# A change to a kernel

A Trainium2 kernel in Tile for eight cores. Each change is traced through the code before it is run; then its result is given, and at the end why.

## The inputs

From the reference program:

~~~python
kernel_name = 'mk_adj_resnorm_d2_adj_r2_54c998'
~~~

The reference program's inputs, by name, type and shape, before any split over the cores:

~~~text
x: bfloat16 [8, 2048, 128]
adj: bfloat16 [8, 2048, 2048]
L0_gnn_W: bfloat16 [128, 128]
L0_gnn_a: bfloat16 [128, 1]
L0_gnn_ln_g: bfloat16 [128]
L0_gnn_ln_b: bfloat16 [128]
L0_gnn_W1: bfloat16 [128, 128]
L0_gnn_b1: bfloat16 [128]
L0_gnn_W2: bfloat16 [128, 128]
L0_gnn_b2: bfloat16 [128]
L0_gnn_W3: bfloat16 [128, 128]
L0_gnn_b3: bfloat16 [128]
L1_gnn_W_proj: bfloat16 [128, 128]
L1_gnn_a_w: bfloat16 [1, 65]
L1_gnn_bias: bfloat16 [128]
~~~

## The kernel

This version passes the check below.

~~~python
import concourse.bass as bass
from concourse import mybir
from concourse.bass import MemoryType
from concourse.masks import make_identity
BF = mybir.dt.bfloat16
F32 = mybir.dt.float32
A = mybir.AluOpType
AF = mybir.ActivationFunctionType
AX = mybir.AxisListType
N = 2048
F = 128
NT = 16
H = 4
CT = 8
EPS = 1e-5
def input_shard_spec():
    b = ("core_a", "core_b", "hbm")
    return {"x": (b, None, None), "adj": (b, None, None)}
def kernel(tc, ins, outs):
    nc = tc.nc
    V, S, G, T = nc.vector, nc.scalar, nc.gpsimd, nc.tensor
    x = ins["x"][0]
    adj = ins["adj"][0]
    out = outs[0]
    nc.scalar.preload_act_table_set("natural_log_exp_and_others")
    import contextlib
    from collections import deque
    ET = mybir.EngineType
    with contextlib.ExitStack() as st:
        const = st.enter_context(tc.tile_pool(name="const", bufs=1))
        zp = st.enter_context(tc.tile_pool(name="zp", bufs=1, space=MemoryType.PSUM))
        ap_ = st.enter_context(tc.tile_pool(name="ap", bufs=1, space=MemoryType.PSUM))
        strm = st.enter_context(tc.tile_pool(name="strm", bufs=2))
        pc0 = st.enter_context(tc.tile_pool(name="pc0", bufs=1))
        wk = st.enter_context(tc.tile_pool(name="wk", bufs=1))
        dram = st.enter_context(tc.tile_pool(name="dram", bufs=1, space=MemoryType.DRAM))
        l0cm = tc.tile_pool(name="l0", bufs=1)
        l0 = l0cm.__enter__()
        def zt(k, shape, dt):
            return zp.tile(shape, dt, name=f"z{k}", tag=f"z{k}")
        def acct(shape, dt):
            return ap_.tile(shape, dt, name="acc", tag="acc")
        ms = tc.manual_schedule(engines={ET.PE, ET.Activation, ET.DVE, ET.Pool, ET.SP})
        st.enter_context(ms)
        def load(name, ap, shape, pool=const, eng=nc.scalar):
            t = pool.tile(shape, BF, name=name)
            eng.dma_start(out=t[:], in_=ap)
            return t
        aw = ins["L1_gnn_a_w"]
        xs = l0.tile([128, NT, F], BF, name="xs")
        blk = l0.tile([128, NT, 64], BF, name="blk")
        xsrc = x.rearrange("(t p) f -> p t f", p=128)
        nc.sync.dma_start(out=xs[:, 0:8], in_=xsrc[:, 0:8])
        W_ = load("W_", ins["L0_gnn_W"][:, :], [128, 128], l0)
        a_ = load("a_", ins["L0_gnn_a"][:, :], [128, 1], l0)
        weh = load("weh", aw[0, 64:65].partition_broadcast(128), [128, 1], l0)
        for hf in range(2):
            src = bass.AP(adj.tensor, adj.offset + hf * (64 * N + 64), [[N, 64], [128 * N + 128, NT], [1, 64]])
            nc.sync.dma_start(out=blk[64 * hf:64 * hf + 64], in_=src)
        nc.sync.dma_start(out=xs[:, 8:16], in_=xsrc[:, 8:16])
        ads = {}
        def adload(i):
            ads[i] = strm.tile([128, N], BF, name="ad", tag="ad", bufs=2)
            nc.sync.dma_start(out=ads[i][:], in_=adj[i * 128:(i + 1) * 128, :])
        adload(0)
        W1 = load("W1", ins["L0_gnn_W1"][:, :], [128, 128], l0)
        W2 = load("W2", ins["L0_gnn_W2"][:, :], [128, 128], l0)
        W3 = load("W3", ins["L0_gnn_W3"][:, :], [128, 128], l0)
        adload(1)
        idt = const.tile([128, 128], BF, name="idt")
        make_identity(nc, idt[:])
        Wp = load("Wp", ins["L1_gnn_W_proj"][:, :], [128, 128], l0, nc.gpsimd)
        wlr = l0.tile([128, 2], BF, name="wlr")
        for k in range(2):
            nc.gpsimd.dma_start(out=wlr[:, k:k + 1], in_=bass.AP(aw[0, 0:64].tensor, aw[0, 0:64].offset + 32 * k, [[0, 4], [1, 32], [1, 1]]))
        b1h = load("b1h", ins["L0_gnn_b1"][:].unsqueeze(1), [128, 1], l0, nc.gpsimd)
        b2h = load("b2h", ins["L0_gnn_b2"][:].unsqueeze(1), [128, 1], l0, nc.gpsimd)
        b3r = load("b3r", ins["L0_gnn_b3"][:].unsqueeze(0), [1, 128], l0, nc.gpsimd)
        lnb = load("lnb", ins["L0_gnn_ln_b"][:].partition_broadcast(128), [128, 128], l0, nc.gpsimd)
        lng = load("lng", ins["L0_gnn_ln_g"][:].partition_broadcast(128), [128, 128], l0, nc.gpsimd)
        bia = load("bia", ins["L1_gnn_bias"][:].partition_broadcast(128), [128, 128], const, nc.gpsimd)
        LR = l0.tile([128, 8], BF, name="LR")
        V.memset(LR[:], 0.0)
        ones1 = const.tile([1, 128], BF, name="ones1")
        V.memset(ones1[:], 1.0)
        zero = const.tile([128, 264], BF, name="zero")
        V.memset(zero[:], 0.0)
        epsc = const.tile([128, 1], F32, name="epsc")
        V.memset(epsc[:], EPS)
        w08 = const.tile([128, 1], F32, name="w08")
        w02 = const.tile([128, 1], F32, name="w02")
        wpen = const.tile([128, 1], F32, name="wpen")
        HT = 8
        Pbs = [l0.tile([128, HT, 128], BF, name=f"Pb{k}") for k in range(2)]
        V.memset(Pbs[0][:], 0.0)
        V.memset(Pbs[1][:], 0.0)
        warm = zt(0, [128, 1024], F32)
        for k in range(24):
            T.matmul(warm[:, (k % 2) * 512:(k % 2) * 512 + 264], zero[:, 0:128], zero[:], start=True, stop=True)
        x1 = const.tile([128, NT, F], BF, name="x1")
        g = const.tile([128, NT, H, 33], BF, name="g")
        g2 = const.tile([128, NT, H, 33], BF, name="g2")
        cc = const.tile([128, NT, H], F32, name="cc")
        ncc = const.tile([128, NT, H], F32, name="ncc")
        el = const.tile([128, NT, H], F32, name="el")
        U = [pc0.tile([128, N], BF, name=f"U{i}") for i in range(CT)]
        AT = [None, None]
        AT[0] = pc0.tile([128, NT, 1024], BF, name="AT0")
        def prep_u(i):
            S.activation(U[i][:], ads[i][:], AF.Exp, scale=w08[:, 0:1])
        adm = {}
        def prep_m(i, eng):
            pen = strm.tile([128, N], BF, name="pen", tag="pen", bufs=2)
            V.tensor_scalar(pen[:], ads[i][:], 1e-5, wpen[:, 0:1], A.is_le, A.mult)
            eng.tensor_tensor(pen[:], ads[i][:], pen[:], A.add)
            adm[i] = pen
        def prep_t(i, k):
            c, t = divmod(i, CT)
            pt = zt(k, [128, NT, 128], BF)
            for j in range(NT):
                T.transpose(pt[:, j, :], adm[i][:, j * 128:(j + 1) * 128], idt[:])
            S.activation(AT[c][:, :, t * 128:(t + 1) * 128], pt[:], AF.Exp, scale=w02[:, 0:1])
        def rstd_of(mv, nt, pool, nm):
            lnv = pool.tile([128, nt], F32, name=nm + "l", tag=nm + "l")
            S.activation(lnv[:], mv[:, :, 1], AF.Ln, bias=epsc[:, 0:1])
            r = pool.tile([128, nt], F32, name=nm + "r", tag=nm + "r")
            S.activation(r[:], lnv[:], AF.Exp, scale=-0.5)
            return r
        b1 = const.tile([128, 1], F32, name="b1")
        b2 = const.tile([128, 1], F32, name="b2")
        WT = l0.tile([128, 128], BF, name="WT")
        WpT = l0.tile([128, 128], BF, name="WpT")
        sm = l0.tile([128, 16], BF, name="sm")
        xb = l0.tile([128, NT, F], BF, name="xb")
        def setup_a():
            V.tensor_scalar(w08[:], weh[:], 0.8, None, A.mult)
            V.tensor_scalar(w02[:], weh[:], 0.2, None, A.mult)
            V.tensor_scalar(wpen[:], weh[:], -1e36, None, A.mult)
            wT_ps = zt(2, [128, 128], BF)
            T.transpose(wT_ps[:], W_[:], idt[:])
            V.tensor_copy(WT[:], wT_ps[:])
            sm_ps = zt(2, [128, 16], F32)
            T.matmul(sm_ps[:, 0:1], WT[:], a_[:], start=True, stop=True)
            V.tensor_copy(sm[:, 0:1], sm_ps[:, 0:1])
        def setup_b():
            V.tensor_copy(b1[:], b1h[:])
            V.tensor_copy(b2[:], b2h[:])
            for h in range(H):
                q = slice(32 * h, 32 * h + 32)
                V.tensor_copy(LR[q, h:h + 5:4], wlr[q, :])
            wpT_ps = zt(2, [128, 128], BF)
            T.transpose(wpT_ps[:], Wp[:], idt[:])
            V.tensor_copy(WpT[:], wpT_ps[:])
            sm_ps = zt(2, [128, 16], F32)
            T.matmul(sm_ps[:, 1:9], Wp[:], LR[:], start=True, stop=True)
            V.tensor_copy(sm[:, 1:9], sm_ps[:, 1:9])
        def l0_half(hv):
            t0 = hv * HT
            ts = slice(t0, t0 + HT)
            def lt(shape, dt, nm):
                return l0.tile(shape, dt, name=f"{nm}_{hv}")
            xT_ps = zt(hv, [128, HT, 128], BF)
            for t in range(HT):
                T.transpose(xT_ps[:, t, :], xs[:, t0 + t, :], idt[:])
            xT = lt([128, HT, 128], BF, "xT")
            V.tensor_copy(xT[:], xT_ps[:])
            yield
            e_ps = acct([128, 1024], F32)
            for t in range(HT):
                T.matmul(e_ps[:, t:t + 1], xT[:, t, :], sm[:, 0:1], start=True, stop=True)
            e = lt([128, HT], F32, "e")
            e0 = lt([128, HT], F32, "e0")
            V.tensor_copy(e0[:], e_ps[:, 0:HT])
            V.scalar_tensor_tensor(e[:], e0[:], 0.2, e0[:], A.mult, A.max)
            wh_ps = zt(hv, [128, HT, 128], F32)
            for t in range(HT):
                T.matmul(wh_ps[:, t, :], xT[:, t, :], W_[:], start=True, stop=True)
            Wh = lt([128, HT, 128], BF, "Wh")
            S.activation(Wh[:], wh_ps[:], AF.Copy)
            yield
            lg = lt([128, HT, 64], F32, "lg")
            V.tensor_tensor(lg[:], blk[:, ts, :], e[:].unsqueeze(2).to_broadcast([128, HT, 64]), A.mult)
            mx = lt([128, HT], F32, "mx")
            V.tensor_reduce(mx[:], lg[:], AX.X, A.max)
            V.tensor_tensor(lg[:], lg[:], mx[:].unsqueeze(2).to_broadcast([128, HT, 64]), A.subtract)
            pe = lt([128, HT, 64], BF, "pe")
            S.activation(pe[:], lg[:], AF.Exp)
            yield
            sme = lt([128, HT], F32, "sme")
            V.tensor_reduce(sme[:], pe[:], AX.X, A.add)
            rs = lt([128, HT], F32, "rs")
            V.reciprocal(rs[:], sme[:])
            Pb = Pbs[hv]
            for hf in range(2):
                q = slice(64 * hf, 64 * hf + 64)
                V.tensor_tensor(Pb[q, :, q], pe[q], rs[q].unsqueeze(2).to_broadcast([64, HT, 64]), A.mult)
            PT_ps = zt(hv, [128, HT, 128], BF)
            for t in range(HT):
                T.transpose(PT_ps[:, t, :], Pb[:, t, :], idt[:])
            yield
            PT = lt([128, HT, 128], BF, "PT")
            V.tensor_copy(PT[:], PT_ps[:])
            oT_ps = zt(hv, [128, HT, 128], F32)
            for t in range(HT):
                T.matmul(oT_ps[:, t, :], Wh[:, t, :], PT[:, t, :], start=True, stop=True)
            oT = lt([128, 1024], BF, "oT")
            S.activation(oT[:], oT_ps[:].rearrange("p a b -> p (a b)"), AF.Copy)
            yield
            prev = oT
            for nm, W, b in (("y1", W1, b1), ("y2", W2, b2)):
                yp = zt(hv, [128, 1024], F32)
                for k in range(2):
                    T.matmul(yp[:, k * 512:(k + 1) * 512], W[:], prev[:, k * 512:(k + 1) * 512], start=True, stop=True)
                y = lt([128, 1024], BF, nm)
                S.activation(y[:], yp[:], AF.Identity, bias=b[:, 0:1])
                yield
                y01 = l0.tile([128, 1024], BF, name="y01", tag="y01", bufs=2)
                V.tensor_scalar(y01[:], y[:], 0.01, None, A.mult)
                V.tensor_tensor(y[:], y[:], y01[:], A.max)
                prev = y
            zz = zt(hv, [128, HT, 128], F32)
            for t in range(HT):
                T.matmul(zz[:, t, :], PT[:, t, :], Wh[:, t, :], start=True, stop=False)
                T.matmul(zz[:, t, :], ones1[:], b3r[:], start=False, stop=False)
                T.matmul(zz[:, t, :], prev[:, t * 128:(t + 1) * 128], W3[:], start=False, stop=True)
            yield
            st6 = lt([128, HT, 6], F32, "st6")
            mv = lt([128, HT, 2], F32, "mv")
            for t in range(HT):
                V.bn_stats(st6[:, t, :], zz[:, t, :])
            for t in range(HT):
                V.bn_aggr(mv[:, t, :], st6[:, t, :])
            r = rstd_of(mv, HT, l0, f"ra{hv}")
            yield
            zn = lt([128, HT, 128], BF, "zn")
            for t in range(HT):
                V.tensor_scalar(zn[:, t, :], zz[:, t, :], mv[:, t, 0:1], r[:, t:t + 1], A.subtract, A.mult)
            V.tensor_tensor(zn[:], zn[:], lng[:].unsqueeze(1).to_broadcast([128, HT, 128]), A.mult)
            V.tensor_tensor(zn[:], zn[:], xb[:, ts, :], A.add)
            yield
            st6 = lt([128, HT, 6], F32, "st6b")
            mv = lt([128, HT, 2], F32, "mvb")
            for t in range(HT):
                V.bn_stats(st6[:, t, :], zn[:, t, :])
            for t in range(HT):
                V.bn_aggr(mv[:, t, :], st6[:, t, :])
            r = rstd_of(mv, HT, l0, f"rb{hv}")
            yield
            for t in range(HT):
                V.tensor_scalar(x1[:, t0 + t, :], zn[:, t, :], mv[:, t, 0:1], r[:, t:t + 1], A.subtract, A.mult)
            xT_ps = zt(hv, [128, HT, 128], BF)
            for t in range(HT):
                T.transpose(xT_ps[:, t, :], x1[:, t0 + t, :], idt[:])
            yield
            x1T = lt([128, HT, 128], BF, "x1T")
            V.tensor_copy(x1T[:], xT_ps[:])
            s_ps = acct([128, 1024], F32)
            for t in range(HT):
                T.matmul(s_ps[:, t * 8:t * 8 + 8], x1T[:, t, :], sm[:, 1:9], start=True, stop=True)
            sv = s_ps[:, 0:HT * 8].rearrange("p (t k) -> p t k", k=8)
            h_ps = zt(hv, [128, HT, H, 32], F32)
            for t in range(HT):
                T.matmul(h_ps[:, t].rearrange("p h d -> p (h d)"), x1T[:, t, :], WpT[:], start=True, stop=True)
            S.activation(el[:, ts, :], sv[:, :, 0:4], AF.Exp, scale=0.8)
            es = lt([128, HT, H], F32, "es")
            S.activation(es[:], sv[:, :, 4:8], AF.Exp)
            S.activation(cc[:, ts, :], sv[:, :, 4:8], AF.Exp, scale=-0.8)
            es2 = lt([128, HT, H], F32, "es2")
            S.activation(es2[:], sv[:, :, 4:8], AF.Exp, scale=0.2)
            yield
            if hv == 0:
                mkD(0, 0)
            V.tensor_scalar(ncc[:, ts, :], cc[:, ts, :], -1.0, None, A.mult)
            V.tensor_copy(g[:, ts, :, 32], es[:])
            V.tensor_copy(g2[:, ts, :, 32], es2[:])
            V.tensor_tensor(g[:, ts, :, 0:32], h_ps[:], es[:].unsqueeze(3).to_broadcast([128, HT, H, 32]), A.mult)
            V.tensor_tensor(g2[:, ts, :, 0:32], h_ps[:], es2[:].unsqueeze(3).to_broadcast([128, HT, H, 32]), A.mult)
        Ds = {}
        def mkD(c, pr, part=None):
            if part is None:
                part = range(CT)
            if (c, pr) not in Ds:
                Ds[c, pr] = wk.tile([128, CT, 2, 128], BF, name="D", tag="D", bufs=2)
            for t in part:
                for hh in range(2):
                    h = pr * 2 + hh
                    V.tensor_scalar(Ds[c, pr][:, t, hh, :], idt[:], el[:, c * CT + t, h:h + 1], None, A.mult)
        gens = [l0_half(0), l0_half(1)]
        def L(hv):
            return lambda: next(gens[hv], None)
        def M(i, eng):
            return lambda: prep_m(i, eng)
        def PU(i):
            return lambda: prep_u(i)
        def PT_(i):
            return lambda: prep_t(i, 2)
        def AL(i):
            return lambda: adload(i)
        def XB():
            G.tensor_tensor(xb[:], xs[:], lnb[:].unsqueeze(1).to_broadcast([128, NT, F]), A.add)
        a, b = L(0), L(1)
        for f in (setup_a, a, PU(0), M(0, G), a, b, setup_b, a, PU(1), M(1, G), b, PT_(0), AL(2), a, b,
                  a, PT_(1), AL(3), PU(2), M(2, G), b, XB, a, b, a, PU(3), PT_(2), AL(4), M(3, G), b, a,
                  b, PU(4), PT_(3), AL(5), M(4, V), a, b, a, PU(5), PT_(4), AL(6), M(5, G), b, a,
                  PU(6), PT_(5), AL(7), M(6, V), b, a, b, a, PU(7), PT_(6), M(7, V), b, a, PT_(7), a, b, b, b, b):
            f()
        for gn in gens:
            assert next(gn, "x") == "x"
        l0cm.__exit__(None, None, None)
        pc1 = st.enter_context(tc.tile_pool(name="pc1", bufs=1))
        U += [pc1.tile([128, N], BF, name=f"U{i}") for i in range(CT, NT)]
        AT[1] = pc1.tile([128, NT, 1024], BF, name="AT1")
        KJ = {0: "PA", 1: "DD"}
        PATJ = ["DD", "PA", "PP", "DD", "PA", "PA", "DD", "PA", "PP", "DD", "PA", "DD", "PA", "PA", "DD", "DD"]
        LAG = {"D": 2, "A": 3, "P": 5}
        rot = [0]
        side = deque()
        ags = {}
        def epi_steps(c):
            ag = ags[c]
            xc = x1[:, c * CT:(c + 1) * CT, :]
            y = wk.tile([128, CT, F], BF, name="y", tag="y", bufs=1)
            st6 = wk.tile([128, CT, 6], F32, name="fst", tag="fst")
            mv = wk.tile([128, CT, 2], F32, name="fmv", tag="fmv")
            V.tensor_tensor(y[:], ag[:], xc, A.add)
            yield
            V.tensor_tensor(y[:], y[:], bia[:].unsqueeze(1).to_broadcast([128, CT, F]), A.add)
            yield
            V.tensor_scalar(ag[:], y[:], 0.5, None, A.mult)
            V.tensor_tensor(y[:], y[:], ag[:], A.max)
            yield
            V.tensor_tensor(y[:], y[:], xc, A.add)
            yield
            for t in range(CT):
                V.bn_stats(st6[:, t, :], y[:, t, :])
                V.bn_aggr(mv[:, t, :], st6[:, t, :])
                if t % 2:
                    yield
            r = rstd_of(mv, CT, wk, "rf")
            yield
            o = wk.tile([128, CT, F], BF, name="o", tag="o", bufs=1)
            for t in range(CT):
                V.tensor_scalar(o[:, t, :], y[:, t, :], mv[:, t, 0:1], r[:, t:t + 1], A.subtract, A.mult)
                if t % 4 == 3:
                    yield
            sd = dram.tile([128, CT * F], BF, name=f"sd{c}")
            nc.sync.dma_start(out=sd[:], in_=o[:].rearrange("p t f -> p (t f)"))
            rv = dram.tile([8, 128, CT * F], BF, name=f"rv{c}")
            with tc.collective(replica_groups=[list(range(8))], shared_outs=[rv[:]], sems=1) as cl:
                (recv,) = cl.sems
                inc = cl.remote_dma_broadcast_einops(rv[:], sd[:], remote_sem=recv, repeat="R p f -> S R p f")
                cl.wait_inc(recv, inc, acquire=[rv[:]])
            for r8 in range(8):
                nc.sync.dma_start(
                    out=out[r8, c * 1024:(c + 1) * 1024, :].rearrange("(t p) f -> p t f", p=128),
                    in_=rv[r8].rearrange("p (t f) -> p t f", t=CT))
        def gen_side(gn):
            def f():
                if next(gn, "x") != "x":
                    side.appendleft(f)
            return f
        accs = {}
        def evac(stg):
            c, pr = stg
            acc = accs[stg]
            if pr == 0:
                ags[c] = wk.tile([128, CT, F], BF, name="ag", tag="ag", bufs=1)
            ag = ags[c]
            for b in range(2):
                av = acc[:, b, 0:264].rearrange("p (t h d) -> p t h d", t=4, h=2)
                rd = wk.tile([128, 4, 2], F32, name="rd", tag="rd", bufs=2)
                V.reciprocal(rd[:], av[:, :, :, 32])
                V.tensor_tensor(ag[:, b * 4:b * 4 + 4, pr * 64:pr * 64 + 64].rearrange("p t (h d) -> p t h d", h=2),
                                av[:, :, :, 0:32], rd[:].unsqueeze(3).to_broadcast([128, 4, 2, 32]), A.mult)
            if pr == 1:
                side.append(gen_side(epi_steps(c)))
        def agg(u):
            c, pr, j, hh, kd, E, kj = u
            stg = (c, pr)
            h = pr * 2 + hh
            if stg not in accs:
                accs[stg] = acct([128, 2, 512], F32)
                for b in range(2):
                    T.matmul(accs[stg][:, b, 0:264], zero[:, 0:128], zero[:], start=True, stop=False)
            acc = accs[stg]
            at = AT[c][:, j, :]
            if hh == 0 and kj != "DD":
                for t in range(CT):
                    o = (t % 4) * 66
                    T.matmul(acc[:, t // 4, o:o + 66], at[:, t * 128:(t + 1) * 128],
                             g2[:, j, pr * 2:pr * 2 + 2, :].rearrange("p h d -> p (h d)"),
                             start=False, stop=False, skip_group_check=True)
            for t in range(CT):
                o = (t % 4) * 66 + hh * 33
                T.matmul(acc[:, t // 4, o:o + 33], E[:, t * 128:(t + 1) * 128], g[:, j, h, :],
                         start=False, stop=False, skip_group_check=True)
        def closestage(stg):
            for b in range(2):
                T.matmul(accs[stg][:, b, 0:264], zero[:, 0:128], zero[:], start=False, stop=True)
            evac(stg)
        units = []
        for c in range(2):
            for pr in range(2):
                for j in range(NT):
                    for hh in range(2):
                        units.append((c, pr, j, hh, PATJ[j][hh], PATJ[j]))
        total = len(units)
        left = {}
        for u in units:
            left[u[0:2]] = left.get(u[0:2], 0) + 1
        pend = []
        order = [(c, pr) for c in range(2) for pr in range(2)]
        cur = 0
        hold = -1
        laterTT = []
        prepq = deque()
        for i in range(CT, NT):
            prepq.append(("m", i))
            prepq.append(("u", i))
            prepq.append(("t", i))
        n = 0
        adload(CT)
        adload(CT + 1)
        while n < total or pend or side or cur < 4:
            if n < total:
                c, pr, j, hh, kd, kj = units[n]
                h = pr * 2 + hh
                if (c, pr) not in Ds:
                    mkD(c, pr)
                z = zt(rot[0] % 3, [128, 1024], F32)
                rot[0] += 1
                for t in range(CT):
                    T.matmul(z[:, t * 128:(t + 1) * 128], U[c * CT + t][:, j * 128:(j + 1) * 128],
                             Ds[c, pr][:, t, hh, :], start=True, stop=True)
                E = wk.tile([128, 1024], BF, name="E", tag="E", bufs=7)
                at = AT[c][:, j, :]
                if kd == "D":
                    V.scalar_tensor_tensor(E[:], z[:], cc[:, j, h:h + 1], at, A.max, A.mult)
                else:
                    R = wk.tile([128, 1024], BF, name="R", tag="R", bufs=4)
                    S.activation(R[:], z[:], AF.Relu, bias=ncc[:, j, h:h + 1])
                    if kd == "P":
                        G.tensor_tensor(E[:], R[:], at, A.mult)
                    else:
                        laterTT.append((n + 1, E, R, at))
                pend.append((n + LAG[kd], (c, pr, j, hh, kd, E, kj)))
                if c == 0 and n >= 2 and (n % 5) in (2, 3, 4) and prepq:
                    while prepq:
                        k, i = prepq.popleft()
                        if k == "m":
                            prep_m(i, V)
                        elif k == "u":
                            prep_u(i)
                            if i + 2 < NT:
                                adload(i + 2)
                        else:
                            prep_t(i, rot[0] % 3)
                            rot[0] += 1
                        break
                if c == 0 and n == 30:
                    mkD(0, 1)
                if c == 0 and n == 60:
                    mkD(1, 0)
            for e in [e for e in laterTT if e[0] <= n]:
                V.tensor_tensor(e[1][:], e[2][:], e[3], A.mult)
                laterTT.remove(e)
            if side:
                side.popleft()()
            if n >= hold and cur < 4:
                due = [p for p in pend if p[0] <= n and p[1][0:2] == order[cur]]
                due.sort(key=lambda p: p[0])
                for p in due:
                    agg(p[1])
                    pend.remove(p)
                    left[order[cur]] -= 1
                if left[order[cur]] == 0:
                    closestage(order[cur])
                    cur += 1
                    hold = n + 2
            n += 1
~~~

## The check

Each version is built for the chip and then run in the instruction-level simulator with its race detector on. The run must end, and the outputs must be finite and agree with the reference within bounds. A version can fail by a data race, a semaphore race, a deadlock, NaN or inf, wrong values, a read of memory that it has not written, or a refusal by the build. The simulator fills memory that was never written with NaN and refuses most reads of bytes that still belong to an earlier tile. Tile gives a tile its slot at its first write; tiles of one tag take their slots in the order in which the code first writes them, while other ready work may be reordered; a deadlock over slots is found when the kernel is built. The race detector takes semaphore waits and drains, with what follows from them, as order. Queue order serves between TensorE's matmuls and transposes, except in the row-tile case below; on another engine it does not order a compute instruction's write after an earlier compute instruction's read, whatever the distance. It also counts as data races, when nothing orders them, two engines on one PSUM bank and 32-partition quadrant, reads included; two matmuls from different row tiles of one tiling mode into one bank and quadrant; and two Pool instructions in which different Q7 cores both read or both write the same 16 partitions, the cores being counted from each operand's start partition. A wait on an engine's compute instruction covers its earlier compute instructions. Most reads of SBUF or PSUM bytes last written under another tensor's name are refused, padding included.

## Change 1, to the kernel above

~~~diff
--- before.py
+++ after.py
@@ -102,24 +102,28 @@
         g2 = const.tile([128, NT, H, 33], BF, name="g2")
         cc = const.tile([128, NT, H], F32, name="cc")
         ncc = const.tile([128, NT, H], F32, name="ncc")
-        el = const.tile([128, NT, H], F32, name="el")
+        el = const.tile([128, NT, H], BF, name="el")
         U = [pc0.tile([128, N], BF, name=f"U{i}") for i in range(CT)]
         AT = [None, None]
         AT[0] = pc0.tile([128, NT, 1024], BF, name="AT0")
-        def prep_u(i):
-            S.activation(U[i][:], ads[i][:], AF.Exp, scale=w08[:, 0:1])
+        def prep_u(i, k):
+            q = slice(k * 1024, k * 1024 + 1024)
+            S.activation(U[i][:, q], ads[i][:, q], AF.Exp, scale=w08[:, 0:1])
         adm = {}
-        def prep_m(i, eng):
+        def prep_m(i):
             pen = strm.tile([128, N], BF, name="pen", tag="pen", bufs=2)
             V.tensor_scalar(pen[:], ads[i][:], 1e-5, wpen[:, 0:1], A.is_le, A.mult)
-            eng.tensor_tensor(pen[:], ads[i][:], pen[:], A.add)
+            nc.gpsimd.dma_start(out=pen[:], in_=adj[i * 128:(i + 1) * 128, :], accum_op=A.add)
             adm[i] = pen
+        pts = {}
         def prep_t(i, k):
+            pts[i] = zt(k, [128, NT, 128], BF)
+            for j in range(NT):
+                T.transpose(pts[i][:, j, :], adm[i][:, j * 128:(j + 1) * 128], idt[:])
+        def prep_x(i, k):
             c, t = divmod(i, CT)
-            pt = zt(k, [128, NT, 128], BF)
-            for j in range(NT):
-                T.transpose(pt[:, j, :], adm[i][:, j * 128:(j + 1) * 128], idt[:])
-            S.activation(AT[c][:, :, t * 128:(t + 1) * 128], pt[:], AF.Exp, scale=w02[:, 0:1])
+            q = slice(k * 8, k * 8 + 8)
+            S.activation(AT[c][:, q, t * 128:(t + 1) * 128], pts[i][:, q, :], AF.Exp, scale=w02[:, 0:1])
         def rstd_of(mv, nt, pool, nm):
             lnv = pool.tile([128, nt], F32, name=nm + "l", tag=nm + "l")
             S.activation(lnv[:], mv[:, :, 1], AF.Ln, bias=epsc[:, 0:1])
@@ -233,8 +237,8 @@
             r = rstd_of(mv, HT, l0, f"ra{hv}")
             yield
             zn = lt([128, HT, 128], BF, "zn")
-            for t in range(HT):
-                V.tensor_scalar(zn[:, t, :], zz[:, t, :], mv[:, t, 0:1], r[:, t:t + 1], A.subtract, A.mult)
+            V.tensor_tensor(zn[:], zz[:], mv[:, :, 0].unsqueeze(2).to_broadcast([128, HT, 128]), A.subtract)
+            V.tensor_tensor(zn[:], zn[:], r[:].unsqueeze(2).to_broadcast([128, HT, 128]), A.mult)
             V.tensor_tensor(zn[:], zn[:], lng[:].unsqueeze(1).to_broadcast([128, HT, 128]), A.mult)
             V.tensor_tensor(zn[:], zn[:], xb[:, ts, :], A.add)
             yield
@@ -246,8 +250,8 @@
                 V.bn_aggr(mv[:, t, :], st6[:, t, :])
             r = rstd_of(mv, HT, l0, f"rb{hv}")
             yield
-            for t in range(HT):
-                V.tensor_scalar(x1[:, t0 + t, :], zn[:, t, :], mv[:, t, 0:1], r[:, t:t + 1], A.subtract, A.mult)
+            V.tensor_tensor(zn[:], zn[:], mv[:, :, 0].unsqueeze(2).to_broadcast([128, HT, 128]), A.subtract)
+            V.tensor_tensor(x1[:, ts, :], zn[:], r[:].unsqueeze(2).to_broadcast([128, HT, 128]), A.mult)
             xT_ps = zt(hv, [128, HT, 128], BF)
             for t in range(HT):
                 T.transpose(xT_ps[:, t, :], x1[:, t0 + t, :], idt[:])
@@ -282,27 +286,38 @@
             if (c, pr) not in Ds:
                 Ds[c, pr] = wk.tile([128, CT, 2, 128], BF, name="D", tag="D", bufs=2)
             for t in part:
-                for hh in range(2):
-                    h = pr * 2 + hh
-                    V.tensor_scalar(Ds[c, pr][:, t, hh, :], idt[:], el[:, c * CT + t, h:h + 1], None, A.mult)
+                pass
+            V.tensor_tensor(Ds[c, pr][:], idt[:].unsqueeze(1).unsqueeze(1).to_broadcast([128, CT, 2, 128]),
+                            el[:, c * CT:c * CT + CT, pr * 2:pr * 2 + 2].unsqueeze(3).to_broadcast([128, CT, 2, 128]), A.mult)
         gens = [l0_half(0), l0_half(1)]
         def L(hv):
             return lambda: next(gens[hv], None)
-        def M(i, eng):
-            return lambda: prep_m(i, eng)
-        def PU(i):
-            return lambda: prep_u(i)
-        def PT_(i):
-            return lambda: prep_t(i, 2)
-        def AL(i):
-            return lambda: adload(i)
         def XB():
             G.tensor_tensor(xb[:], xs[:], lnb[:].unsqueeze(1).to_broadcast([128, NT, F]), A.add)
+        pieces = deque()
+        for i in range(CT):
+            pieces.extend([("u", i, 0), ("u", i, 1), ("x", i, 0), ("x", i, 1)])
+        def pp(cnt):
+            def f():
+                for _ in range(cnt):
+                    if not pieces:
+                        return
+                    k, i, q = pieces.popleft()
+                    if k == "u":
+                        if q == 0:
+                            prep_m(i)
+                        else:
+                            prep_t(i, 2)
+                        prep_u(i, q)
+                        if q == 1 and i + 2 < CT:
+                            adload(i + 2)
+                    else:
+                        prep_x(i, q)
+            return f
         a, b = L(0), L(1)
-        for f in (setup_a, a, PU(0), M(0, G), a, b, setup_b, a, PU(1), M(1, G), b, PT_(0), AL(2), a, b,
-                  a, PT_(1), AL(3), PU(2), M(2, G), b, XB, a, b, a, PU(3), PT_(2), AL(4), M(3, G), b, a,
-                  b, PU(4), PT_(3), AL(5), M(4, V), a, b, a, PU(5), PT_(4), AL(6), M(5, G), b, a,
-                  PU(6), PT_(5), AL(7), M(6, V), b, a, b, a, PU(7), PT_(6), M(7, V), b, a, PT_(7), a, b, b, b, b):
+        P1, P2, P3 = pp(1), pp(2), pp(3)
+        for f in (setup_a, a, P1, a, b, P1, setup_b, a, b, P1, XB, a, b, P1, a, b, P1, a, b, P1, a, b, P2, a, b,
+                  P3, a, b, P3, a, b, P3, a, b, P3, a, b, P3, a, P3, b, a, P3, b, P3, a, b, b, b, b, pp(32)):
             f()
         for gn in gens:
             assert next(gn, "x") == "x"
@@ -310,8 +325,18 @@
         pc1 = st.enter_context(tc.tile_pool(name="pc1", bufs=1))
         U += [pc1.tile([128, N], BF, name=f"U{i}") for i in range(CT, NT)]
         AT[1] = pc1.tile([128, NT, 1024], BF, name="AT1")
-        KJ = {0: "PA", 1: "DD"}
-        PATJ = ["DD", "PA", "PP", "DD", "PA", "PA", "DD", "PA", "PP", "DD", "PA", "DD", "PA", "PA", "DD", "DD"]
+        SEQ = [list("DPDA" * 4 + "PADPDA" + "PADPDA" + "DPDA"), list("DPDAPA" * 4 + "DPDA" + "DPDA")]
+        def stage_units(c, pr):
+            us, js, open_ = [], iter(range(NT)), {}
+            for k in SEQ[c]:
+                cl = "D" if k == "D" else "R"
+                if cl in open_:
+                    us.append((c, pr, open_.pop(cl), 1, k, cl))
+                else:
+                    open_[cl] = next(js)
+                    us.append((c, pr, open_[cl], 0, k, cl))
+            assert not open_ and len(us) == 32
+            return us
         LAG = {"D": 2, "A": 3, "P": 5}
         rot = [0]
         side = deque()
@@ -384,7 +409,7 @@
                     T.matmul(accs[stg][:, b, 0:264], zero[:, 0:128], zero[:], start=True, stop=False)
             acc = accs[stg]
             at = AT[c][:, j, :]
-            if hh == 0 and kj != "DD":
+            if hh == 0 and kj != "D":
                 for t in range(CT):
                     o = (t % 4) * 66
                     T.matmul(acc[:, t // 4, o:o + 66], at[:, t * 128:(t + 1) * 128],
@@ -401,9 +426,7 @@
         units = []
         for c in range(2):
             for pr in range(2):
-                for j in range(NT):
-                    for hh in range(2):
-                        units.append((c, pr, j, hh, PATJ[j][hh], PATJ[j]))
+                units += stage_units(c, pr)
         total = len(units)
         left = {}
         for u in units:
@@ -415,9 +438,7 @@
         laterTT = []
         prepq = deque()
         for i in range(CT, NT):
-            prepq.append(("m", i))
-            prepq.append(("u", i))
-            prepq.append(("t", i))
+            prepq.extend([("u", i, 0), ("u", i, 1), ("x", i, 0), ("x", i, 1)])
         n = 0
         adload(CT)
         adload(CT + 1)
@@ -444,19 +465,19 @@
                     else:
                         laterTT.append((n + 1, E, R, at))
                 pend.append((n + LAG[kd], (c, pr, j, hh, kd, E, kj)))
-                if c == 0 and n >= 2 and (n % 5) in (2, 3, 4) and prepq:
-                    while prepq:
-                        k, i = prepq.popleft()
-                        if k == "m":
-                            prep_m(i, V)
-                        elif k == "u":
-                            prep_u(i)
-                            if i + 2 < NT:
-                                adload(i + 2)
+                if c == 0 and n >= 2 and n % 2 == 0 and prepq:
+                    k, i, q = prepq.popleft()
+                    if k == "u":
+                        if q == 0:
+                            prep_m(i)
                         else:
                             prep_t(i, rot[0] % 3)
                             rot[0] += 1
-                        break
+                        prep_u(i, q)
+                        if q == 1 and i + 2 < NT:
+                            adload(i + 2)
+                    else:
+                        prep_x(i, q)
                 if c == 0 and n == 30:
                     mkD(0, 1)
                 if c == 0 and n == 60:
~~~

### Trace

1. Hunks in order.
- `el` becomes BF, [128, 16, 4].
- `prep_u(i, k)` does a 1024-column half of U[i].
- `prep_m(i)` forms `pen` on V, then adds adj rows by an accumulating DMA from gpsimd.
- `prep_t` now only transposes into `pts[i] = zt(k, ...)`. `prep_x(i, k)` does the exponential of j-blocks 8k..8k+7 from `pts[i]`.
- The two normalisations in `l0_half` become broadcast tensor_tensor pairs.
- `mkD` becomes one broadcast tensor_tensor over [128, 8, 2, 128].
- The setup list is replaced by `pieces` of four per i, popped by P1, P2, P3 and pp(32).
- `PATJ` becomes `SEQ` and `stage_units`. `kj` becomes "D" or "R", and the test in `agg` follows.
- `prepq` holds the same four pieces per i, popped on even n when c == 0.

2. `el` in BF. The writer is `S.activation(el[:, ts, :], ...)`, and the only reader is the new `mkD`, which takes it as a tensor input, not a pointer scalar. U times el then carries one bf16 factor, and D was already rounded to bf16. The extra rounding is about 0.4% at worst on one factor. Is the half-0 read safe? `mkD(0, 0)` reads tiles 0..7, written by half 0 in its previous piece. It is in order.

3. `prep_m`. The V op writes `pen` fully, then the DMA adds adj[i*128:(i+1)*128]. Accumulate is allowed only from the gpsimd queue, which is the one used. Source and destination are both BF, so there is no cast. The readers are the transposes of `prep_t(i)`, which Tile makes wait on the DMA through the tile. `pen` has 2 slots, and pen(i+2) is written after the transposes of i have been issued. This is clean.

4. `ad` slots. `adload(2)` is issued after `prep_u(0, 1)`, the last reader of ads[0]; ads[7] is loaded after i=5, and 8 and 9 after the pieces have run out. All accessors of the evicted tile come earlier in the code.

5. Normalisations. `zz` (PSUM) is one tensor input and `mv[:, :, 0]` (SBUF) the other, so only one input is from PSUM. `zn` in BF takes one more rounding between the subtract and the multiply, which is small. `x1[:, ts, :]` is covered for 8 tiles. This is legal.

6. `stage_units`. SEQ[0] has 16+6+6+4 = 32 letters with D = 8+2+2+2 = 14, so R = 18. SEQ[1] has 24+4+4 = 32 with D = 8+2+2 = 12, so R = 20. All counts are even: 7+9 = 16 and 6+10 = 16 values of j. `open_` ends empty. For R, hh 0 adds the g2 term for both heads once. The formula is intact.

7. PSUM slot z2 in the setup. `zt` has bufs=1, so tag z2 holds one tile at a time. List the calls of the new tuple:
- setup_a (z2: wT_ps, then sm_ps, each copied out by V at once)
- a (step 1)
- P1 = ("u", 0, 0): prep_m(0), prep_u(0, 0)
- a (step 2), b (step 1)
- P1 = ("u", 0, 1): `prep_t(i, 2)`, so 16 transposes write pts[0] in z2, then prep_u(0, 1)
- setup_b: `wpT_ps = zt(2, [128, 128], BF)` and `T.transpose(wpT_ps[:], Wp[:], idt[:])`
- a (step 3), b (step 2)
- P1 = ("x", 0, 0)
- XB, a, b
- P1 = ("x", 0, 1)

Is pts[0] finished when wpT_ps is first written? No. Its readers, both `prep_x(0, ·)`, stand later in the code. The old list had `PT_(0)` after `setup_b`, with its activation inside the same call.

8. Can the wait still be met? `ms = tc.manual_schedule(engines={ET.PE, ET.Activation, ET.DVE, ET.Pool, ET.SP})` keeps each engine in code order, as its name and arguments show. The waits are then:
- PE: the transpose into wpT_ps needs z2 released, which needs S to complete prep_x(0, 0) and prep_x(0, 1).
- S: before prep_x(0, 0) stands `S.activation(pe[:], lg[:], AF.Exp)` of half 0, step 3. It needs V's `lg`.
- V: before those `lg` ops stands `V.tensor_copy(WpT[:], wpT_ps[:])` of setup_b. It needs the PE transpose.

So PE waits on S, S on V and V on PE. The cycle closes. A second path also closes it: S's `Wh` of half 1 (b, step 2) needs matmuls that follow the wpT transpose on PE, and it too stands before prep_x(0, 0).

9. Could the scheduler escape by hoisting prep_x? Its inputs (pts[0], w02) are ready, but the Activation queue is listed in the manual schedule, so it keeps its place. The order of first writes within tag z2 is fixed in any case: pts[0] before wpT_ps. The cycle does not depend on timing.

10. Main loop, same question. `prep_t(i, rot[0] % 3)` at even n and `prep_x(i, 1)` at n+4. Trip n=0 uses z0, n=1 z1, n=2 z2 (with u 8,0), n=3 z0, and n=4 z1 with pts[8] in z2. Then n=5 z0, n=6 z1 (x 8,0) and n=7 z2. The matmuls of n=7 need pts[8] released, but ("x", 8, 1) comes at n=8. Unit 7 of SEQ[0] is "A", and its `S.activation(R[:], z[:], ...)` waits for the n=7 matmuls and stands ahead of prep_x(8, 1) on S. This is a second slot cycle, independent of the first.

11. The rest of the setup. For i=1..7 pts[i] in z2 competes only with its neighbours, in order u1, x0, x1 and then the next u1, and the halves use z0 and z1. That part is sound. `AT[0]` and `U[0]` to `U[7]` are filled before the loop.

12. Weighing. Numerics, operand legality and accumulating-DMA order all hold up. The cycle over z2 between pts[0] and wpT_ps is certain on the fixed order and is met first, when the kernel is built. The n=7 cycle would follow. The forecast is a deadlock over PSUM slots.

Verdict before the run: it deadlocks (chance of passing: 3 in 100).

### Result

The version deadlocked.

~~~text
concourse.bass_interp.DeadlockException: Deadlock detected!
Tile ad_440 (needed by I-441, InstDMACopy from kernel.py::64) is waiting for a slot of tag 'ad' (without tag= or offset=, a tile's tag is its name) of pool 'strm' (bufs=2); all of that tag's slots are held by ad_140, ad_302.
Tile z2_310 (needed by I-311, InstMatmult from kernel.py::156) is waiting for a slot of tag 'z2' (without tag= or offset=, a tile's tag is its name) of pool 'zp' (bufs=1); all of that tag's slots are held by z2_284.
If the tiles on a line above must be live at the same time, raise bufs= for their tag or give some of them another tag.
Core 0, ins I-312, InstTensorCopy from kernel.py::157 deadlocked waiting for instruction I-311, InstMatmult from kernel.py::156 to complete in instruction I-312
Core 0, ins I-314, InstMatmult from kernel.py::159 deadlocked waiting for instruction I-311, InstMatmult from kernel.py::156 to start in instruction I-314
Core 0, ins I-315, InstTensorCopy from kernel.py::160 deadlocked waiting for instruction I-314, InstMatmult from kernel.py::159 to complete in instruction I-315
Core 0, ins I-315, InstTensorCopy from kernel.py::160 deadlocked waiting for instruction I-312, InstTensorCopy from kernel.py::157 to start in instruction I-315
Core 0, ins I-315, InstTensorCopy from kernel.py::160 deadlocked waiting for instruction I-311, InstMatmult from kernel.py::156 to start in instruction I-315
Core 0, ins I-317, InstTensorTensor from kernel.py::186 deadlocked waiting for instruction I-315, InstTensorCopy from kernel.py::160 to start in instruction I-317
Core 0, ins I-319, InstTensorReduce from kernel.py::188 deadlocked waiting for instruction I-317, InstTensorTensor from kernel.py::186 to complete in instruction I-319
Core 0, ins I-320, InstTensorTensor from kernel.py::189 deadlocked waiting for instruction I-319, InstTensorReduce from kernel.py::188 to complete in instruction I-320
[cut]
~~~

## Trying a fix

Steps 7 and 8 found this: z2_310 at I-311 is wpT_ps, z2_284 is pts[0]; ad_440 waits downstream. Step 10 is the same slip. Each half needs its own PSUM tile, read within the piece. Also, even n from 2 to 62 pop only 31 of 32 pieces.

~~~diff
--- before.py
+++ after.py
@@ -116,13 +116,11 @@
             nc.gpsimd.dma_start(out=pen[:], in_=adj[i * 128:(i + 1) * 128, :], accum_op=A.add)
             adm[i] = pen
-        pts = {}
-        def prep_t(i, k):
-            pts[i] = zt(k, [128, NT, 128], BF)
-            for j in range(NT):
-                T.transpose(pts[i][:, j, :], adm[i][:, j * 128:(j + 1) * 128], idt[:])
-        def prep_x(i, k):
+        def prep_x(i, k, s):
             c, t = divmod(i, CT)
             q = slice(k * 8, k * 8 + 8)
-            S.activation(AT[c][:, q, t * 128:(t + 1) * 128], pts[i][:, q, :], AF.Exp, scale=w02[:, 0:1])
+            pt = zt(s, [128, 8, 128], BF)
+            for j in range(8):
+                T.transpose(pt[:, j, :], adm[i][:, (k * 8 + j) * 128:(k * 8 + j + 1) * 128], idt[:])
+            S.activation(AT[c][:, q, t * 128:(t + 1) * 128], pt[:], AF.Exp, scale=w02[:, 0:1])
         def rstd_of(mv, nt, pool, nm):
             lnv = pool.tile([128, nt], F32, name=nm + "l", tag=nm + "l")
@@ -307,11 +305,9 @@
                         if q == 0:
                             prep_m(i)
-                        else:
-                            prep_t(i, 2)
                         prep_u(i, q)
                         if q == 1 and i + 2 < CT:
                             adload(i + 2)
                     else:
-                        prep_x(i, q)
+                        prep_x(i, q, 2)
             return f
         a, b = L(0), L(1)
@@ -466,17 +462,15 @@
                         laterTT.append((n + 1, E, R, at))
                 pend.append((n + LAG[kd], (c, pr, j, hh, kd, E, kj)))
-                if c == 0 and n >= 2 and n % 2 == 0 and prepq:
+                if c == 0 and n % 2 == 0 and prepq:
                     k, i, q = prepq.popleft()
                     if k == "u":
                         if q == 0:
                             prep_m(i)
-                        else:
-                            prep_t(i, rot[0] % 3)
-                            rot[0] += 1
                         prep_u(i, q)
                         if q == 1 and i + 2 < NT:
                             adload(i + 2)
                     else:
-                        prep_x(i, q)
+                        prep_x(i, q, rot[0] % 3)
+                        rot[0] += 1
                 if c == 0 and n == 30:
                     mkD(0, 1)
~~~

Every z tile of the preparation is now written and read inside one piece, so no slot wait points at later code. Each pen is still read before pen(i+2) is written. Even n from 0 to 62 gives 32 pops, so ("x", 15, 1) runs before c becomes 1. PSUM size is unchanged. What remains is the extra bf16 rounding and the accumulating DMA. Chance of passing: 77 in 100.

The patched version passed the check.

The run confirms that the patched version builds, ends race-free and meets the bounds, the bf16 rounding and accumulating DMA included; it was not run on a chip. It does not prove each hunk alone. The patch cures the fault. It gives up transposing all 16 blocks one piece ahead of their exponentials. Moving `setup_b` before the second `P1` would mend only the setup's cycle; the loop's would remain.

## Why change 1 failed

The deciding rule, from the check's text and the message, is that a tile waits for its tag's slot until the holder's accessors finish. Here those accessors stand behind work that needs the waiting tile. In the passing kernel `PT_(0)` came after `setup_b`, and its activation was in the same call.

A second fault lay in the piece count, which no run reached: each piece in a queue popped by a condition on the trip must be popped before the first read of what that piece writes. Otherwise `("x", 15, 1)` is dropped and stage (1, 0) reads a part of `AT[1]` that is not written.

On a chip. The build stops while the instructions are being ordered, so no program exists and nothing reaches a chip.

The trace in hindsight. The forecast of a deadlock was right. Steps 7 and 8 decided it. Steps 8 and 9 rested on the name `manual_schedule` for engine order; the printed waits agree with it on V and do not show Activation's part. Step 10's second cycle (rot 5 gives z2 at n = 4, n = 7 needs z2, `prep_x(8, 1)` comes at n = 8) recounts correctly but was not run. The patched version lacks it, since each half's transposes and exponential share one call.

The trace did not count the pops of `prepq` against the even trips. Step 2 is wrong to count an extra rounding: `idt` holds only 0 and 1 and `D` is BF, so the old `mkD` already rounded `el` to bf16, and writing `el` in BF gives the same `D`. The added rounding is that of step 5. The failing run computed nothing, so it says nothing of it; the patched version keeps those lines unchanged and met the check's bounds, which agrees with step 5.

To carry over. When a change splits a producer and its readers into separately scheduled pieces, list every tile of the tag in code order, whatever its slot count. Check that no first write that needs the held slot falls between them while an in-order engine must pass work depending on that write before reaching the readers. Then count the pieces against the trips that pop them.
